# First raw Bass version of the macaron block: a three-stage software pipeline (first FFN, gated recurrent cell, second FFN) over 16 tiles of 64 steps on all five engines, with hand-written semaphores

A Trainium2 kernel in raw Bass, reviewed for correctness before it was run.

## The reference

~~~python
import numpy as np
import jax
import jax.numpy as jnp
def _softmax(x, axis=-1):
    return jax.nn.softmax(x, axis=axis)
def _gelu(x):
    return jax.nn.gelu(x, approximate=True)
def _silu(x):
    return jax.nn.silu(x)
def _sigmoid(x):
    return jax.nn.sigmoid(x)
def _layernorm(x, axis=-1, eps=1e-05):
    m = jnp.mean(x, axis=axis, keepdims=True)
    v = jnp.var(x, axis=axis, keepdims=True)
    return (x - m) / jnp.sqrt(v + eps)
def _scatter_add(tgt, idx, src, axis=0):
    return tgt.at[idx].add(src)
def _segment_sum(src, seg, n):
    return jax.ops.segment_sum(src, seg, n)
kernel_name = 'mk_macaron_d1_jaxref_r8_3f96a9'
def setup_inputs(seed: int=0):
    np.random.seed(seed)
    _w = jnp.asarray
    def _L0_attn_setup():
        import jax, jax.numpy as jnp
        import numpy as np
        B, T, D = (8, 256, 128)
        H, N = (8, 32)
        def _xavier(key, shape, fan_in, fan_out):
            lim = float(np.sqrt(6.0 / (fan_in + fan_out)))
            return jax.random.uniform(key, shape, jnp.float32, -lim, lim)
        def _reference_tuple_inner(x, W_in, W_k, W_v, W_q, W_beta, b_beta, W_out):
            b, t, d = x.shape
            h, n = b_beta.shape
            xp = jax.nn.silu(jnp.einsum('btd,ed->bte', x, W_in))
            def proj(W):
                return jnp.einsum('btd,md->btm', xp, W).reshape(b, t, h, n).transpose(1, 0, 2, 3)
            k_all = proj(W_k)
            v_all = proj(W_v)
            q_all = proj(W_q)
            beta_all = jax.nn.sigmoid(proj(W_beta) + b_beta)
            S0 = jnp.zeros((b, h, n, n), x.dtype)
            def step(S, inp):
                k, v, q, beta = inp
                kn = k / (jnp.linalg.norm(k, axis=-1, keepdims=True) + 1e-06)
                retrieved = jnp.einsum('bhij,bhj->bhi', S, kn)
                delta = v - retrieved
                S = jnp.tanh(beta[..., None] * S + delta[..., None] * kn[..., None, :])
                Sq = jnp.einsum('bhij,bhj->bhi', S, q)
                out = Sq * jax.nn.silu(Sq)
                return (S, out)
            S_final, outs = jax.lax.scan(step, S0, (k_all, v_all, q_all, beta_all))
            cell_out = outs.transpose(1, 0, 2, 3).reshape(b, t, h * n)
            y = jnp.einsum('btm,dm->btd', cell_out, W_out)
            return (y, S_final)
        key = jax.random.key(seed)
        ks = jax.random.split(key, 8)
        x = jax.random.normal(ks[0], (B, T, D), jnp.float32)
        W_in = _xavier(ks[1], (D, D), D, D)
        W_k = _xavier(ks[2], (H * N, D), N, D)
        W_v = _xavier(ks[3], (H * N, D), N, D)
        W_q = _xavier(ks[4], (H * N, D), N, D)
        W_beta = _xavier(ks[5], (H * N, D), N, D)
        b_beta = jnp.full((H, N), 2.0, jnp.float32)
        W_out = _xavier(ks[6], (D, H * N), H * N, D)
        return {'x': x, 'W_in': W_in, 'W_k': W_k, 'W_v': W_v, 'W_q': W_q, 'W_beta': W_beta, 'b_beta': b_beta, 'W_out': W_out}
    _L0_attn_in = _L0_attn_setup()
    def _L0_ffn_setup():
        import jax, jax.numpy as jnp
        import numpy as np
        TOP_K = 8
        key = jax.random.key(seed)
        ks = jax.random.split(key, 6)
        B, S, D, F, E = (2, 128, 128, 64, 64)
        x = jax.random.normal(ks[0], (B, S, D), dtype=jnp.float32)
        centroids = jax.random.normal(ks[1], (E, D), dtype=jnp.float32) * 0.05
        expert_biases = jnp.zeros((E,), dtype=jnp.float32)
        Ws_up = jax.random.normal(ks[2], (D, F), dtype=jnp.float32) / np.sqrt(D)
        Ws_down = jax.random.normal(ks[3], (F, D), dtype=jnp.float32) / np.sqrt(F)
        W_up = jax.random.normal(ks[4], (E, D, F), dtype=jnp.float32) / np.sqrt(D)
        W_down = jax.random.normal(ks[5], (E, F, D), dtype=jnp.float32) / np.sqrt(F)
        return {'x': x, 'centroids': centroids, 'expert_biases': expert_biases, 'Ws_up': Ws_up, 'Ws_down': Ws_down, 'W_up': W_up, 'W_down': W_down}
    _L0_ffn_in = _L0_ffn_setup()
    _d = {'L0_attn_x': _L0_attn_in['x'], 'L0_attn_W_in': _L0_attn_in['W_in'], 'L0_attn_W_k': _L0_attn_in['W_k'], 'L0_attn_W_v': _L0_attn_in['W_v'], 'L0_attn_W_q': _L0_attn_in['W_q'], 'L0_attn_W_beta': _L0_attn_in['W_beta'], 'L0_attn_b_beta': _L0_attn_in['b_beta'], 'L0_attn_W_out': _L0_attn_in['W_out'], 'L0_ffn_centroids': _L0_ffn_in['centroids'], 'L0_ffn_expert_biases': _L0_ffn_in['expert_biases'], 'L0_ffn_Ws_up': _L0_ffn_in['Ws_up'], 'L0_ffn_Ws_down': _L0_ffn_in['Ws_down'], 'L0_ffn_W_up': _L0_ffn_in['W_up'], 'L0_ffn_W_down': _L0_ffn_in['W_down']}
    _x0 = _d['L0_attn_x']
    _d['L0_attn_x'] = jax.random.normal(jax.random.fold_in(jax.random.key(seed), 1), (2, 1024, 128), dtype=_x0.dtype)
    del _x0
    return _d
def reference(L0_attn_x, L0_attn_W_in, L0_attn_W_k, L0_attn_W_v, L0_attn_W_q, L0_attn_W_beta, L0_attn_b_beta, L0_attn_W_out, L0_ffn_centroids, L0_ffn_expert_biases, L0_ffn_Ws_up, L0_ffn_Ws_down, L0_ffn_W_up, L0_ffn_W_down):
    def _L0_attn_ref(x, W_in, W_k, W_v, W_q, W_beta, b_beta, W_out):
        import jax, jax.numpy as jnp
        import numpy as np
        B, T, D = (8, 256, 128)
        H, N = (8, 32)
        def _xavier(key, shape, fan_in, fan_out):
            lim = float(np.sqrt(6.0 / (fan_in + fan_out)))
            return jax.random.uniform(key, shape, jnp.float32, -lim, lim)
        def _reference_tuple_inner(x, W_in, W_k, W_v, W_q, W_beta, b_beta, W_out):
            b, t, d = x.shape
            h, n = b_beta.shape
            xp = jax.nn.silu(jnp.einsum('btd,ed->bte', x, W_in))
            def proj(W):
                return jnp.einsum('btd,md->btm', xp, W).reshape(b, t, h, n).transpose(1, 0, 2, 3)
            k_all = proj(W_k)
            v_all = proj(W_v)
            q_all = proj(W_q)
            beta_all = jax.nn.sigmoid(proj(W_beta) + b_beta)
            S0 = jnp.zeros((b, h, n, n), x.dtype)
            def step(S, inp):
                k, v, q, beta = inp
                kn = k / (jnp.linalg.norm(k, axis=-1, keepdims=True) + 1e-06)
                retrieved = jnp.einsum('bhij,bhj->bhi', S, kn)
                delta = v - retrieved
                S = jnp.tanh(beta[..., None] * S + delta[..., None] * kn[..., None, :])
                Sq = jnp.einsum('bhij,bhj->bhi', S, q)
                out = Sq * jax.nn.silu(Sq)
                return (S, out)
            S_final, outs = jax.lax.scan(step, S0, (k_all, v_all, q_all, beta_all))
            cell_out = outs.transpose(1, 0, 2, 3).reshape(b, t, h * n)
            y = jnp.einsum('btm,dm->btd', cell_out, W_out)
            return (y, S_final)
        return _reference_tuple_inner(x, W_in, W_k, W_v, W_q, W_beta, b_beta, W_out)[0]
    def _L0_ffn_ref(x, centroids, expert_biases, Ws_up, Ws_down, W_up, W_down):
        import jax, jax.numpy as jnp
        import numpy as np
        TOP_K = 8
        B, S, D = x.shape
        E = centroids.shape[0]
        T = B * S
        xf = x.reshape(T, D)
        shared = jax.nn.silu(xf @ Ws_up) @ Ws_down
        aff = xf @ centroids.T
        biased = aff + expert_biases
        _, idx = jax.lax.top_k(biased, TOP_K)
        sel = jnp.take_along_axis(aff, idx, axis=1)
        w = jax.nn.sigmoid(sel)
        w = w / (jnp.sum(w, axis=-1, keepdims=True) + 1e-08)
        cw = jnp.zeros((T, E), dtype=x.dtype).at[jnp.arange(T)[:, None], idx].add(w)
        h = jax.nn.silu(jnp.einsum('td,edf->etf', xf, W_up))
        y = jnp.einsum('etf,efd->etd', h, W_down)
        routed = jnp.einsum('etd,te->td', y, cw)
        return (shared + routed).reshape(B, S, D)
    x = L0_attn_x
    x = x + 0.5 * _L0_ffn_ref(_layernorm(x, axis=-1), L0_ffn_centroids, L0_ffn_expert_biases, L0_ffn_Ws_up, L0_ffn_Ws_down, L0_ffn_W_up, L0_ffn_W_down)
    x = x + _L0_attn_ref(_layernorm(x, axis=-1), L0_attn_W_in, L0_attn_W_k, L0_attn_W_v, L0_attn_W_q, L0_attn_W_beta, L0_attn_b_beta, L0_attn_W_out)
    x = x + 0.5 * _L0_ffn_ref(_layernorm(x, axis=-1), L0_ffn_centroids, L0_ffn_expert_biases, L0_ffn_Ws_up, L0_ffn_Ws_down, L0_ffn_W_up, L0_ffn_W_down)
    return x
_drawn_inputs = setup_inputs
def setup_inputs(seed=0):
    import zlib
    import numpy as np
    out = dict(_drawn_inputs(seed))
    spreads = {'L0_attn_b_beta': (2.0, 0.2), 'L0_ffn_expert_biases': (0.0, 0.1)}
    factors = {}
    for name, (base, spread) in spreads.items():
        noise = np.random.default_rng([zlib.crc32(name.encode()), seed]).standard_normal(out[name].shape)
        drawn = base * np.exp(spread * noise) if base else spread * noise
        out[name] = jnp.asarray(drawn.astype(out[name].dtype))
    for name, factor in factors.items():
        out[name] = (out[name] * factor).astype(out[name].dtype)
    return out
~~~

## The kernel

A first version; none has passed the check yet.

The kernel runs the whole block in one program. In trip k it does the first mixture-of-experts FFN on tile k, the tanh recurrence on tile k-1 and the second FFN on tile k-2, so both FFNs share one pass over the resident expert weights. Keys and queries go through DRAM and return broadcast over partitions; a value column in `KB` against a ones column in `SR` makes one product and one reduce yield the delta. Square roots are done with `pow` on GpSimd, so ScalarE stays on Silu, Tanh and simple functions, and every hand-off between engines is a counted semaphore.

~~~python
from contextlib import ExitStack
import concourse.bass as bass
from concourse import mybir
F32 = mybir.dt.float32
ALU = mybir.AluOpType
ACT = mybir.ActivationFunctionType
AX = mybir.AxisListType
P = 128
D = 128
HEADS, N = 8, 32
M = HEADS * N
E, F = 64, 64
EC = E * F // P
B, T = 2, 1024
STEPS = 64
TILES = T // STEPS
G = 4
GRP = 16
NGRP = STEPS // GRP
RING = 32
HALF = STEPS // 2
W1 = N + 1
LN_EPS, NORM_EPS, SUM_EPS = 1e-5, 1e-6, 1e-8
CH = EC + 1
GD, GT, GA = 13, 3, 3
PD, PP, PT, PA = 9, 2, 3, 7
BCAST = 0
def macaron_program(nc, x, w_in, w_k, w_v, w_q, w_beta, b_beta, w_out, cent, ebias, ws_up, ws_down, w_up, w_down,
                    out, key_rows, query_rows):
    with ExitStack() as ctx:
        def sb(name, shape):
            return ctx.enter_context(nc.sbuf_tensor(name, shape, F32))
        def ps(name):
            return ctx.enter_context(nc.psum_tensor(name, [P, 512], F32))
        def sem(name):
            return ctx.enter_context(nc.semaphore(name))
        WU = sb("WU", [P, EC, 2, F])
        WD = sb("WD", [P, EC, D])
        WSU = sb("WSU", [P, F])
        WSD = sb("WSD", [F, D])
        CENT = sb("CENT", [P, E])
        EB = sb("EB", [P, E])
        WIN = sb("WIN", [P, D])
        WK = sb("WK", [P, M])
        WQ = sb("WQ", [P, M])
        WV = sb("WV", [P, M])
        WB = sb("WB", [P, M])
        WO = sb("WO", [P, 2, D])
        BB = sb("BB", [P, 2])
        IDENT = sb("IDENT", [P, P])
        SEL = sb("SEL", [E, E, F])
        POW = sb("POW", [P, 16])
        XA = sb("XA", [P, D])
        X1N = sb("X1N", [P, D])
        X1P = sb("X1P", [P, D])
        X2 = sb("X2", [P, D])
        OT = sb("OT", [P, D])
        XT = sb("XT", [P, 2, P])
        CT = sb("CT", [E, 2, P])
        HS = sb("HS", [P, 2, 2, P])
        HG = sb("HG", [P, 2, 2, P])
        HSH = sb("HSH", [F, 2, P])
        st = [sb(f"st{u}", [P, 6]) for u in range(3)]
        mv = [sb(f"mv{u}", [P, 2]) for u in range(3)]
        ve = [sb(f"ve{u}", [P, 1]) for u in range(3)]
        rstd = [sb(f"rstd{u}", [P, 1]) for u in range(3)]
        xn = [sb(f"xn{u}", [P, D]) for u in range(3)]
        biased = [sb(f"biased{u}", [P, E]) for u in range(2)]
        top8 = [sb(f"top8{u}", [P, 8]) for u in range(2)]
        rest = [sb(f"rest{u}", [P, E]) for u in range(2)]
        chosen = [sb(f"chosen{u}", [P, E]) for u in range(2)]
        th_aff = [sb(f"th_aff{u}", [P, E]) for u in range(2)]
        w2 = [sb(f"w2{u}", [P, E]) for u in range(2)]
        wsum = [sb(f"wsum{u}", [P, 3]) for u in range(2)]
        cw = [sb(f"cw{u}", [P, E]) for u in range(2)]
        XNT = sb("XNT", [P, P])
        XP = sb("XP", [P, P])
        KSQ = sb("KSQ", [P, M])
        KSS = sb("KSS", [P, 4, HEADS])
        KT = sb("KT", [P, HEADS, W1])
        QT = sb("QT", [P, M])
        VN = sb("VN", [P, 2, B, STEPS])
        BN = sb("BN", [P, 2, B, STEPS])
        BT = sb("BT", [P, 2, B, STEPS])
        KB = sb("KB", [P, STEPS, G, W1])
        QB = sb("QB", [P, STEPS, G, N])
        SR = sb("SR", [P, RING, G, W1])
        PR = sb("PR", [P, G, W1])
        DEL = sb("DEL", [P, G])
        WT = sb("WT", [P, G, N])
        QS = sb("QS", [P, G, N])
        UU = sb("UU", [P, G, N])
        PQ = sb("PQ", [P, STEPS, G, N])
        SQS = sb("SQS", [P, STEPS, G])
        CO = sb("CO", [P, 2, B, STEPS])
        up_ps = [ps("up0"), ps("up1")]
        acc = [ps("acc0"), ps("acc1")]
        gate_ps = ps("gate_ps")
        cell_ps = ps("cell_ps")
        kq_ps = ps("kq_ps")
        vb_ps = ps("vb_ps")
        weights_in = sem("weights_in")
        consts = sem("consts")
        x_in = sem("x_in")
        gd = [sem("gd0"), sem("gd1")]
        gp = [sem("gp0"), sem("gp1")]
        gt = [sem("gt0"), sem("gt1")]
        ga = [sem("ga0"), sem("ga1")]
        up_done, silu_done, gated, down_done = sem("up_done"), sem("silu_done"), sem("gated"), sem("down_done")
        x1_done, out_ready, out_stored = sem("x1_done"), sem("out_ready"), sem("out_stored")
        pd, pp, pt, pa = sem("pd"), sem("pp"), sem("pt"), sem("pa")
        k_stored, q_stored, kb_in, qb_in, v_placed, beta_placed = (sem(s) for s in (
            "k_stored", "q_stored", "kb_in", "qb_in", "v_placed", "beta_placed"))
        prod_done, delta_done, outer_done, u_done, s_done, bs_done, pq_done = (sem(s) for s in (
            "prod_done", "delta_done", "outer_done", "u_done", "s_done", "bs_done", "pq_done"))
        sq_done, osilu_done, co_done, y_done, x2_done = (sem(s) for s in (
            "sq_done", "osilu_done", "co_done", "y_done", "x2_done"))
        def each_iteration(eng, body):
            body(0, (True, False, False))
            body(1, (True, True, False))
            with eng.Fori(2, TILES - 1) as k:
                body(k, (True, True, True))
            body(TILES - 1, (True, True, True))
            body(TILES, (False, True, True))
            body(TILES + 1, (False, False, True))
        def g_of(h):
            return slice(2 * h, 2 * h + 2)
        NW = 15
        block = ctx.enter_context(nc.Block())
        @block.sync
        def _(sp):
            sp.dma_start(XA[0:STEPS, :], x[0, 0:STEPS, :]).then_inc(x_in, 16)
            sp.dma_start(XA[STEPS:P, :], x[1, 0:STEPS, :]).then_inc(x_in, 16)
            for dst, src in ((CENT[:], cent), (EB[:], ebias.partition_broadcast(P)), (WSU[:], ws_up), (WSD[:], ws_down),
                             (WU[:], w_up.rearrange("(c m) d f -> d c m f", m=2)),
                             (WD[:], w_down.rearrange("(c m) f d -> (m f) c d", m=2)),
                             (WIN[:], w_in), (WK[:], w_k), (WQ[:], w_q), (WV[:], w_v), (WB[:], w_beta),
                             (WO[:], w_out.rearrange("(h p) d -> p h d", h=2)),
                             (BB[:], b_beta)):
                sp.dma_start(dst, src).then_inc(weights_in, 16)
            def iteration(k, has):
                if has[0]:
                    for b in range(B):
                        if b == 0:
                            sp.wait_ge(pd, k * PD + 8)
                        dst = key_rows.rearrange("s t (b h) w -> b t h s w", b=B)[b]
                        for h in range(2):
                            sp.dma_start(dst[:, h], KT[b * STEPS:(b + 1) * STEPS, 4 * h:4 * h + 4, :]).then_inc(k_stored, 16)
                    for b in range(B):
                        if b == 0:
                            sp.wait_ge(pa, k * PA + 4)
                        dst = query_rows.rearrange("s t (b h) w -> b t h s w", b=B)[b]
                        for h in range(2):
                            sp.dma_start(dst[:, h], QT[b * STEPS:(b + 1) * STEPS, 128 * h:128 * h + 128].rearrange(
                                "t (s w) -> t s w", s=4)).then_inc(q_stored, 16)
                    sp.wait_ge(x1_done, 2 * k + 2)
                    if not isinstance(k, int) or k + 1 < TILES:
                        for b in range(B):
                            sp.dma_start(XA[b * STEPS:(b + 1) * STEPS, :],
                                         x[b, bass.ds((k + 1) * STEPS, STEPS), :]).then_inc(x_in, 16)
                if has[2]:
                    sp.wait_ge(out_ready, k - 1)
                    for b in range(B):
                        sp.dma_start(out[b, bass.ds((k - 2) * STEPS, STEPS), :],
                                     OT[b * STEPS:(b + 1) * STEPS, :]).then_inc(out_stored, 16)
                if has[0]:
                    sp.wait_ge(k_stored, 64 * (k + 1))
                    sp.wait_ge(q_stored, 64 * (k + 1))
                    for r in range(NGRP):
                        if has[1]:
                            sp.wait_ge(pq_done, (k - 1) * STEPS + GRP * (r + 1))
                        for s in range(4):
                            rows = slice(N * s, N * s + N)
                            steps = slice(GRP * r, GRP * r + GRP)
                            sp.dma_start(KB[rows, steps, :, :].rearrange("p t g w -> p (t g w)"),
                                         key_rows[s, steps].rearrange("t g w -> (t g w)").partition_broadcast(N)).then_inc(kb_in, 16)
                            sp.dma_start(QB[rows, steps, :, :].rearrange("p t g w -> p (t g w)"),
                                         query_rows[s, steps].rearrange("t g w -> (t g w)").partition_broadcast(N)).then_inc(qb_in, 16)
                    sp.wait_ge(kb_in, 64 * NGRP * (k + 1))
                    sp.wait_ge(qb_in, 64 * NGRP * (k + 1))
            each_iteration(sp, iteration)
            sp.wait_ge(out_stored, 32 * TILES)
        @block.gpsimd
        def _(pool):
            pool.memset(IDENT[:], 0.0).then_inc(consts, 1)
            pool.memset(POW[:, 0:8], -0.5)
            pool.memset(POW[:, 8:16], 0.5).then_inc(consts, 1)
            pool.wait_ge(consts, 2)
            pool.affine_select(out=IDENT[:], in_=IDENT[:], compare_op=ALU.not_equal, fill=1.0, base=0,
                               pattern=[[-1, P]], channel_multiplier=1).then_inc(consts, 1)
            pool.wait_ge(consts, 5)
            pool.tensor_copy(SEL[:], IDENT[0:E, 0:E].unsqueeze(2).to_broadcast([E, E, F])).then_inc(consts, 1)
            def iteration(k, has):
                for u, j in ((1, k - 2), (0, k)):
                    if has[2 if u else 0]:
                        pool.wait_ge(gd[u], j * GD + 3)
                        pool.tensor_tensor(rstd[u][:], ve[u][:], POW[:, 0:1], ALU.pow).then_inc(gp[u], 1)
                if has[0]:
                    pool.wait_ge(pd, k * PD + 3)
                    pool.tensor_tensor(rstd[2][:], ve[2][:], POW[:, 0:1], ALU.pow).then_inc(pp, 1)
                    pool.wait_ge(pd, k * PD + 5)
                    pool.tensor_tensor(KSS[:, 1, :], KSS[:, 0, :], POW[:, 8:16], ALU.pow).then_inc(pp, 1)
            each_iteration(pool, iteration)
        @block.tensor
        def _(pe):
            pe.wait_ge(weights_in, 16 * 13)
            pe.wait_ge(consts, 6)
            def gate_step(u, j, n):
                c = 192 * u
                if n == 1:
                    pe.wait_ge(gd[u], j * GD + 4)
                    pe.transpose(gate_ps[:, c:c + P], xn[u][:], IDENT[:]).then_inc(gt[u], 1)
                elif n == 2:
                    pe.wait_ge(ga[u], j * GA + 1)
                    pe.matmul(gate_ps[:, c + P:c + P + E], XT[:, u, :], CENT[:], start=True, stop=True).then_inc(gt[u], 1)
                elif n == 3:
                    pe.wait_ge(gd[u], j * GD + 13)
                    pe.transpose(gate_ps[0:E, c:c + P], cw[u][:], IDENT[:]).then_inc(gt[u], 1)
            def up(k, e):
                if e >= 2:
                    pe.wait_ge(silu_done, k * CH + e - 1)
                    pe.wait_ge(gated, k * EC + e - 1)
                if e < EC:
                    pe.matmul(up_ps[e % 2][:, 0:256], WU[:, e, :, :], XT[:, :, :], start=True, stop=True)
                    pe.matmul(up_ps[e % 2][:, 256:512], SEL[:, 2 * e:2 * e + 2, :],
                              CT[:, :, :], start=True, stop=True).then_inc(up_done, 1)
                else:
                    pe.matmul(up_ps[e % 2][0:F, 0:256], WSU[:], XT[:, :, :], start=True, stop=True).then_inc(up_done, 1)
            def down(k, e):
                if e < EC:
                    pe.wait_ge(gated, k * EC + e + 1)
                    for u in range(2):
                        ins = pe.matmul(acc[u][:, 0:D], HG[:, e % 2, u, :], WD[:, e, :], start=(e == 0), stop=False)
                else:
                    pe.wait_ge(silu_done, k * CH + e + 1)
                    for u in range(2):
                        ins = pe.matmul(acc[u][:, 0:D], HSH[:, u, :], WSD[:], start=False, stop=True)
                ins.then_inc(down_done, 1)
            def cell_inputs(k, n):
                if n == 1:
                    pe.wait_ge(pd, k * PD + 4)
                    pe.transpose(cell_ps[:, 384:512], xn[2][:], IDENT[:]).then_inc(pt, 1)
                elif n == 2:
                    pe.wait_ge(pa, k * PA + 1)
                    pe.matmul(gate_ps[:, 384:512], WIN[:], XNT[:], start=True, stop=True).then_inc(pt, 1)
                elif n == 3:
                    pe.wait_ge(pa, k * PA + 2)
                    pe.matmul(kq_ps[:, 0:M], XP[:], WK[:], start=True, stop=True)
                    pe.matmul(kq_ps[:, M:2 * M], XP[:], WQ[:], start=True, stop=True)
                    for h in range(2):
                        pe.matmul(vb_ps[:, P * h:P * h + P], WV[:, P * h:P * h + P], XP[:], start=True, stop=True)
                        ins = pe.matmul(vb_ps[:, M + P * h:M + P * h + P], WB[:, P * h:P * h + P], XP[:], start=True, stop=True)
                    ins.then_inc(pt, 1)
            def row_sums(j, half):
                pe.wait_ge(pq_done, j * STEPS + HALF * (half + 1))
                for c in range(N):
                    ins = pe.matmul(cell_ps[:, P * half:P * half + P],
                                    IDENT[:], PQ[:, HALF * half:HALF * half + HALF, :, c],
                                    start=(c == 0), stop=(c == N - 1))
                ins.then_inc(sq_done, 1)
            def cell_output(j):
                pe.wait_ge(co_done, j + 1)
                for h in range(2):
                    ins = pe.matmul(cell_ps[:, 256:384], CO[:, h, :, :], WO[:, h, :],
                                    start=(h == 0), stop=(h == 1))
                ins.then_inc(y_done, 1)
            def iteration(k, has):
                if has[2]:
                    cell_output(k - 2)
                for n in (1, 2, 3):
                    if has[2]:
                        gate_step(1, k - 2, n)
                    if has[0]:
                        gate_step(0, k, n)
                if has[2]:
                    pe.wait_ge(ga[1], (k - 2) * GA + 3)
                if has[0]:
                    pe.wait_ge(ga[0], k * GA + 3)
                up(k, 0)
                up(k, 1)
                for e in range(CH):
                    down(k, e)
                    if e + 2 < CH:
                        up(k, e + 2)
                if has[0]:
                    for n in (1, 2, 3):
                        cell_inputs(k, n)
                if has[1]:
                    row_sums(k - 1, 0)
                    row_sums(k - 1, 1)
            each_iteration(pe, iteration)
        @block.scalar
        def _(act):
            act.preload_act_table_set("silu_and_others")
            act.wait_ge(weights_in, 16 * 13)
            act.wait_ge(consts, 5)
            def gate_step(u, j, n):
                c = 192 * u
                if n == 1:
                    act.wait_ge(gt[u], j * GT + 1)
                    act.copy(XT[:, u, :], gate_ps[:, c:c + P]).then_inc(ga[u], 1)
                elif n == 2:
                    act.wait_ge(gt[u], j * GT + 2)
                    act.activation(th_aff[u][:], gate_ps[:, c + P:c + P + E], ACT.Tanh, scale=0.5).then_inc(ga[u], 1)
                elif n == 3:
                    act.wait_ge(gt[u], j * GT + 3)
                    act.copy(CT[:, u, :], gate_ps[0:E, c:c + P]).then_inc(ga[u], 1)
            def silu(k, e):
                act.wait_ge(up_done, k * CH + e + 1)
                if e < EC:
                    if e >= 2:
                        act.wait_ge(gated, k * EC + e - 1)
                    act.activation(HS[:, e % 2, :, :], up_ps[e % 2][:, 0:256], ACT.Silu).then_inc(silu_done, 1)
                else:
                    act.activation(HSH[:], up_ps[e % 2][0:F, 0:256], ACT.Silu).then_inc(silu_done, 1)
            def cell_inputs(k, n):
                if n == 1:
                    act.wait_ge(pt, k * PT + 1)
                    act.copy(XNT[:], cell_ps[:, 384:512]).then_inc(pa, 1)
                elif n == 2:
                    act.wait_ge(pt, k * PT + 2)
                    act.activation(XP[:], gate_ps[:, 384:512], ACT.Silu).then_inc(pa, 1)
                elif n == 3:
                    act.wait_ge(pt, k * PT + 3)
                    act.activation(KSQ[:], kq_ps[:, 0:M], ACT.Square).then_inc(pa, 1)
                elif n == 4:
                    if not isinstance(k, int) or k >= 1:
                        act.wait_ge(q_stored, 64 * k)
                    act.copy(QT[:], kq_ps[:, M:2 * M]).then_inc(pa, 1)
                elif n == 5:
                    if not isinstance(k, int) or k >= 1:
                        act.wait_ge(v_placed, NGRP * k)
                    act.copy(VN[:].rearrange("p h b t -> p (h b t)"), vb_ps[:, 0:M]).then_inc(pa, 1)
                elif n in (6, 7):
                    h = n - 6
                    if n == 6 and (not isinstance(k, int) or k >= 1):
                        act.wait_ge(beta_placed, k)
                    act.activation(BN[:, h, :, :].rearrange("p b t -> p (b t)"), vb_ps[:, M + P * h:M + P * h + P], ACT.Tanh,
                                   bias=HB[:, h:h + 1], scale=0.5).then_inc(pa, 1)
            HB = sb("HB", [P, 2])
            half_bias = sem("half_bias")
            act.mul(HB[:], BB[:], 0.5).then_inc(half_bias, 1)
            act.wait_ge(half_bias, 1)
            def decayed(j, t, h):
                act.wait_ge(s_done, j * 2 * STEPS + 2 * t + h + 1)
                for hh in range(2):
                    g = 2 * h + hh
                    ins = act.activation(QS[:, g, :], SR[:, (t - 1) % RING, g, 0:N], ACT.Identity,
                                         scale=BT[:, hh, h, t:t + 1])
                ins.then_inc(bs_done, 1)
            def new_state(j, t, h):
                act.wait_ge(u_done, j * 2 * STEPS + 2 * t + h + 1)
                act.activation(SR[:, t % RING, g_of(h), 0:N], UU[:, g_of(h), :], ACT.Tanh).then_inc(s_done, 1)
            def iteration(k, has):
                if has[2]:
                    act.wait_ge(sq_done, 2 * (k - 1))
                    act.activation(SQS[:].rearrange("p t g -> p (t g)"), cell_ps[:, 0:256], ACT.Silu).then_inc(osilu_done, 1)
                for n in (1, 2, 3):
                    if has[2]:
                        gate_step(1, k - 2, n)
                    if has[0]:
                        gate_step(0, k, n)
                for e in range(CH):
                    silu(k, e)
                if has[0]:
                    for n in range(1, PA + 1):
                        cell_inputs(k, n)
                if has[1]:
                    act.wait_ge(beta_placed, k)
                    for h in range(2):
                        decayed(k - 1, 0, h)
                    for t in range(STEPS):
                        for h in range(2):
                            new_state(k - 1, t, h)
                            if t + 1 < STEPS:
                                decayed(k - 1, t + 1, h)
            each_iteration(act, iteration)
        @block.vector
        def _(dve):
            dve.memset(SR[:], 0.0).then_inc(consts, 1)
            dve.memset(KT[:, :, N:W1], 0.0)
            dve.memset(XT[:], 0.0)
            dve.memset(CT[:], 0.0).then_inc(consts, 1)
            dve.wait_ge(consts, 5)
            dve.memset(SR[:, :, :, N:W1], 1.0).then_inc(s_done, 2)
            dve.wait_ge(weights_in, 16 * 13)
            def steady():
                dve.wait_ge(consts, 5)
            def normalise(u, src, n, done, per, j):
                if n == 1:
                    dve.bn_stats(st[u][:], src).then_inc(done, 1)
                elif n == 2:
                    steady()
                    dve.wait_ge(done, j * per + 1)
                    dve.bn_aggr(mv[u][:], st[u][:]).then_inc(done, 1)
                elif n == 3:
                    dve.wait_ge(done, j * per + 2)
                    dve.tensor_scalar(ve[u][:], mv[u][:, 1:2], LN_EPS, None, ALU.add).then_inc(done, 1)
                elif n == 4:
                    dve.tensor_scalar(xn[u][:], src, mv[u][:, 0:1], rstd[u][:], ALU.subtract, ALU.mult).then_inc(done, 1)
            def gate_step(u, j, n):
                src, done = (X2 if u else XA)[:], gd[u]
                c = 192 * u
                if n == 1:
                    if u:
                        dve.wait_ge(x2_done, j + 1)
                    else:
                        dve.wait_ge(x_in, 32 * (j + 1))
                if n == 4:
                    dve.wait_ge(gp[u], j + 1)
                if n <= 4:
                    normalise(u, src, n, done, GD, j)
                elif n == 5:
                    dve.wait_ge(gt[u], j * GT + 2)
                    dve.tensor_tensor(biased[u][:], gate_ps[:, c + P:c + P + E], EB[:], ALU.add).then_inc(done, 1)
                elif n == 6:
                    steady()
                    dve.wait_ge(done, j * GD + 5)
                    dve.max(top8[u][:], biased[u][:]).then_inc(done, 1)
                elif n == 7:
                    steady()
                    dve.wait_ge(done, j * GD + 6)
                    dve.match_replace(rest[u][:], top8[u][:], biased[u][:], -3.0e38).then_inc(done, 1)
                elif n == 8:
                    dve.wait_ge(done, j * GD + 7)
                    dve.tensor_tensor(chosen[u][:], rest[u][:], biased[u][:], ALU.not_equal).then_inc(done, 1)
                elif n == 9:
                    dve.wait_ge(ga[u], j * GA + 2)
                    dve.wait_ge(done, j * GD + 8)
                    dve.scalar_tensor_tensor(w2[u][:], th_aff[u][:], 1.0, chosen[u][:], ALU.add, ALU.mult).then_inc(done, 1)
                elif n == 10:
                    dve.wait_ge(done, j * GD + 9)
                    dve.tensor_reduce(wsum[u][:, 0:1], w2[u][:], AX.X, ALU.add).then_inc(done, 1)
                elif n == 11:
                    dve.wait_ge(done, j * GD + 10)
                    dve.tensor_scalar(wsum[u][:, 1:2], wsum[u][:, 0:1], 0.5, SUM_EPS, ALU.mult, ALU.add).then_inc(done, 1)
                elif n == 12:
                    dve.wait_ge(done, j * GD + 11)
                    dve.reciprocal(wsum[u][:, 2:3], wsum[u][:, 1:2]).then_inc(done, 1)
                elif n == 13:
                    dve.wait_ge(done, j * GD + 12)
                    dve.tensor_scalar(cw[u][:], w2[u][:], wsum[u][:, 2:3], 0.5, ALU.mult, ALU.mult).then_inc(done, 1)
            def gate(k, e):
                dve.wait_ge(silu_done, k * CH + e + 1)
                if e >= 2:
                    dve.wait_ge(down_done, k * CH + e - 1)
                dve.tensor_tensor(HG[:, e % 2, :, :].rearrange("p u t -> p (u t)"), HS[:, e % 2, :, :].rearrange("p u t -> p (u t)"),
                                  up_ps[e % 2][:, 256:512], ALU.mult).then_inc(gated, 1)
            def ffn_sums(k, has):
                dve.wait_ge(down_done, (k + 1) * CH)
                if has[0]:
                    if not isinstance(k, int) or k >= 1:
                        dve.tensor_copy(X1P[:], X1N[:]).then_inc(x1_done, 1)
                    else:
                        dve.memset(X1P[:], 0.0).then_inc(x1_done, 1)
                    dve.wait_ge(x1_done, 2 * k + 1)
                    dve.scalar_tensor_tensor(X1N[:], acc[0][:, 0:D], 0.5, XA[:], ALU.mult, ALU.add).then_inc(x1_done, 1)
                if has[2]:
                    if not isinstance(k, int) or k > 2:
                        dve.wait_ge(out_stored, 32 * (k - 2))
                    dve.scalar_tensor_tensor(OT[:], acc[1][:, 0:D], 0.5, X2[:], ALU.mult, ALU.add).then_inc(out_ready, 1)
            def cell_inputs(k, n):
                if n == 1:
                    dve.wait_ge(x1_done, 2 * k + 2)
                if n == 4:
                    dve.wait_ge(pp, k * PP + 1)
                if n <= 4:
                    normalise(2, X1N[:], n, pd, PD, k)
                elif n == 5:
                    dve.wait_ge(pa, k * PA + 3)
                    dve.tensor_reduce(KSS[:, 0, :], KSQ[:].rearrange("p (h n) -> p h n", h=HEADS), AX.X, ALU.add).then_inc(pd, 1)
                elif n == 6:
                    dve.wait_ge(pp, k * PP + 2)
                    dve.tensor_scalar(KSS[:, 2, :], KSS[:, 1, :], NORM_EPS, -1.0, ALU.add, ALU.mult).then_inc(pd, 1)
                elif n == 7:
                    dve.wait_ge(pd, k * PD + 6)
                    dve.reciprocal(KSS[:, 3, :], KSS[:, 2, :]).then_inc(pd, 1)
                elif n == 8:
                    if not isinstance(k, int) or k >= 1:
                        dve.wait_ge(k_stored, 64 * k)
                    dve.wait_ge(pd, k * PD + 7)
                    dve.tensor_tensor(KT[:, :, 0:N], kq_ps[:, 0:M].rearrange("p (h n) -> p h n", h=HEADS),
                                      KSS[:, 3, :].unsqueeze(2).to_broadcast([P, HEADS, N]), ALU.mult).then_inc(pd, 1)
                elif n == 9:
                    dve.wait_ge(pa, k * PA + 7)
                    dve.tensor_scalar(BN[:], BN[:], 0.5, 0.5, ALU.mult, ALU.add).then_inc(pd, 1)
            def place(k):
                dve.wait_ge(pd, k * PD + 9)
                dve.tensor_copy(BT[:], BN[:]).then_inc(beta_placed, 1)
                for r in range(NGRP):
                    dve.wait_ge(kb_in, 64 * (NGRP * k + r + 1))
                    for b in range(B):
                        steps = slice(GRP * r, GRP * r + GRP)
                        ins = dve.tensor_copy(KB[:, steps, 2 * b:2 * b + 2, N], VN[:, :, b, steps].rearrange("p h t -> p t h"))
                    ins.then_inc(v_placed, 1)
            def n_of(j, t, h):
                return j * 2 * STEPS + 2 * t + h + 1
            def prod(j, t, h):
                if h == 0 and t % GRP == 0:
                    dve.wait_ge(v_placed, NGRP * j + t // GRP + 1)
                dve.wait_ge(s_done, n_of(j, t, h))
                dve.tensor_tensor(PR[:, g_of(h), :], SR[:, (t - 1) % RING, g_of(h), :], KB[:, t, g_of(h), :],
                                  ALU.mult).then_inc(prod_done, 1)
            def delta(j, t, h):
                dve.wait_ge(prod_done, n_of(j, t, h))
                dve.tensor_reduce(DEL[:, g_of(h)], PR[:, g_of(h), :], AX.X, ALU.add).then_inc(delta_done, 1)
            def outer(j, t, h):
                dve.wait_ge(delta_done, n_of(j, t, h))
                dve.tensor_tensor(WT[:, g_of(h), :], KB[:, t, g_of(h), 0:N],
                                  DEL[:, g_of(h)].unsqueeze(2).to_broadcast([P, 2, N]), ALU.mult).then_inc(outer_done, 1)
            def add(j, t, h):
                dve.wait_ge(outer_done, n_of(j, t, h))
                dve.wait_ge(bs_done, n_of(j, t, h))
                dve.tensor_tensor(UU[:, g_of(h), :], QS[:, g_of(h), :], WT[:, g_of(h), :], ALU.subtract).then_inc(u_done, 1)
            def times_q(j, t):
                if t == 0:
                    dve.wait_ge(qb_in, 64 * NGRP * (j + 1))
                if t % HALF == 0 and (not isinstance(j, int) or j >= 1):
                    dve.wait_ge(sq_done, 2 * (j - 1) + t // HALF + 1)
                dve.wait_ge(s_done, n_of(j, t, 1) + 2)
                dve.tensor_tensor(PQ[:, t, :, :], SR[:, t % RING, :, 0:N], QB[:, t, :, :], ALU.mult).then_inc(pq_done, 1)
            def iteration(k, has):
                if has[2]:
                    j = k - 2
                    dve.wait_ge(osilu_done, j + 1)
                    dve.tensor_tensor(CO[:].rearrange("p h b t -> p t b h"), SQS[:].rearrange("p t (b h) -> p t b h", b=B),
                                      cell_ps[:, 0:256].rearrange("p (t b h) -> p t b h", b=B, h=2), ALU.mult).then_inc(co_done, 1)
                    dve.wait_ge(y_done, j + 1)
                    x1 = X1N if isinstance(k, int) and k > TILES else X1P
                    dve.tensor_tensor(X2[:], cell_ps[:, 256:384], x1[:], ALU.add).then_inc(x2_done, 1)
                for n in range(1, GD + 1):
                    if has[2]:
                        gate_step(1, k - 2, n)
                    if has[0]:
                        gate_step(0, k, n)
                for e in range(EC):
                    gate(k, e)
                ffn_sums(k, has)
                if has[0]:
                    for n in range(1, PD + 1):
                        cell_inputs(k, n)
                if has[1]:
                    j = k - 1
                    for t in range(STEPS):
                        prod(j, t, 0)
                        if t:
                            add(j, t - 1, 1)
                        delta(j, t, 0)
                        outer(j, t, 0)
                        if t:
                            times_q(j, t - 1)
                        prod(j, t, 1)
                        add(j, t, 0)
                        delta(j, t, 1)
                        outer(j, t, 1)
                    add(j, STEPS - 1, 1)
                    times_q(j, STEPS - 1)
                if has[0]:
                    place(k)
            each_iteration(dve, iteration)
def kernel(L0_attn_x, L0_attn_W_in, L0_attn_W_k, L0_attn_W_v, L0_attn_W_q, L0_attn_W_beta, L0_attn_b_beta, L0_attn_W_out,
           L0_ffn_centroids, L0_ffn_expert_biases, L0_ffn_Ws_up, L0_ffn_Ws_down, L0_ffn_W_up, L0_ffn_W_down):
    import numpy as np
    import concourse.bacc as bacc
    from concourse.bass_utils import run_bass_kernel_spmd
    nc = bacc.Bacc("TRN2", target_bir_lowering=False, num_devices=1)
    laid_out = {
        "x": L0_attn_x, "w_in": L0_attn_W_in.T, "w_k": L0_attn_W_k.T, "w_v": L0_attn_W_v.T, "w_q": L0_attn_W_q.T,
        "w_beta": L0_attn_W_beta.T, "b_beta": L0_attn_b_beta.reshape(2, P).T, "w_out": L0_attn_W_out.T, "cent": L0_ffn_centroids.T,
        "ebias": L0_ffn_expert_biases, "ws_up": L0_ffn_Ws_up, "ws_down": L0_ffn_Ws_down, "w_up": L0_ffn_W_up,
        "w_down": L0_ffn_W_down,
    }
    arrays, args = {}, []
    for name, a in laid_out.items():
        a = np.ascontiguousarray(a)
        arrays[f"in_{name}"] = a
        args.append(nc.dram_tensor(f"in_{name}", a.shape, F32, kind="ExternalInput").ap())
    args.append(nc.dram_tensor("out_y", (B, T, D), F32, kind="ExternalOutput").ap())
    args.append(nc.dram_tensor("key_rows", (4, STEPS, G, W1), F32, kind="Internal").ap())
    args.append(nc.dram_tensor("query_rows", (4, STEPS, G, N), F32, kind="Internal").ap())
    macaron_program(nc, *args)
    r = run_bass_kernel_spmd(nc, [arrays], core_ids=[0])
    return r.results[0]["out_y"]
~~~

## The check

The check is the build for the chip, then a run in the instruction-level simulator with its race detector on. The run must end, and the outputs must be finite and agree with the reference within bounds. The ways it can end:

A. it passes
B. a data race: two accesses to the same memory (SBUF, PSUM or DRAM) that nothing orders, a PSUM bank conflict among them
C. a semaphore race: a wait that different increments can meet, or an increment or clear that is not ordered with a wait and can change what the wait sees
D. deadlock or hang: instructions wait on each other for ever, whether the build finds the cycle, the simulator stops, or the run times out
E. NaN or inf turns up in an output or on the way
F. wrong values: finite, but they differ from the reference by more than the check allows
G. a read of memory that was never written or still holds another tile's data, or an access out of bounds
H. the build refuses the kernel: no space, an operand or instruction that the hardware rules do not allow, or a check of the builder such as low-precision accumulation
I. the chip stops the program with an error

## The review, before the run

**Space.** SBUF comes to roughly 195 KiB per partition: `KB`, `QB`, `PQ` and `SR` take about 113 KiB, and `WU`, `WD` and `SEL` take 48 KiB. That fits. The eight PSUM tensors fill exactly eight banks.

**Setup semaphore.** `consts` has two producers. Pool adds 1 after the IDENT memset, the second POW memset, the affine_select and the SEL copy. VectorE adds 1 after the `SR` memset and 1 after the `CT` memset.
- The waits for 5 are sound, because the sixth increment (SEL) itself sits behind `pool.wait_ge(consts, 5)`. The wait for 6 needs all of them.
- `pool.wait_ge(consts, 2)` is not sound. It is meant for Pool's own two memsets, but {IDENT, POW}, {IDENT, SR} and {SR, CT} all reach 2.
- Neither VectorE increment is ordered with that wait. The 4224-element SR memset probably finishes later, but only timing says so.

**Key loads.** SP issues 16 KB DMAs per tile on one `kb_in`, 64 counts per group. In trip 0 nothing separates the groups. VectorE waits for partial totals with `dve.wait_ge(kb_in, 64 * (NGRP * k + r + 1))`.
- For r = 0..2, completions of a later group can supply the count. The Trainium skill's DMA page says that DMAs on one queue are not ordered in completion and that in-flight transfers should not share a semaphore.
- VectorE then writes column N of `KB`, which the DMA also writes, with zeros from `KT`. A late DMA would erase v.
- `qb_in`, `k_stored`, `q_stored`, `x_in` and `weights_in` are only awaited at full totals, so they are safe.

**PSUM banks.** `gate_ps` holds both gate streams and the cell input in one bank.
- From trip 2, PE transposes u=0 into columns 0:128 while ScalarE may still be copying columns 192:320 for u=1. Only the per-stream `gt`/`ga` waits exist.
- Already in trip 0, the Tanh on ScalarE and the `biased` add on VectorE both start at `gt` = 2 and read the same columns. The skill's PSUM page counts read against read as a collision.
- In `kq_ps`, the `QT` copy and the `KT` product are likewise unordered.
- `up_ps`, `acc`, `vb_ps` and `cell_ps` are ordered by `silu_done`/`gated`, `down_done`/`gd`, `pa` and `co_done`/`y_done`/`pa`.

**Recurrence counts.** `s_done` starts at 2 from the ones memset. `new_state(t,h)` raises it to 2t+h+3, which is what `prod(t+1,h)`, `decayed(t+1,h)` and `times_q(t)` await.
- `u_done` order (t-1,1), (t,0) matches `n_of`, and `bs_done` matches too. There is no cycle.
- Slot 31 carries state across tiles, since 63 % 32 = 31.
- Reuse of `PQ` is held by `sq_done`, and reuse of `KB`/`QB` by `pq_done`.

**FFN ring.** `up` at e waits for silu and gate of e-2, `HG` waits for down e-2, and `HS` waits for gate e-2. `CH` = 33 and `EC` = 32 are used consistently. The unused halves of `XT` and `CT` are zeroed before trips 0 and 1.

**Edges.** `X1P` against `X1N` is right at trips 16 and 17. `beta_placed`, `v_placed`, `out_stored` and `out_ready` match over all 18 trips. No deadlock found.

**Maths and layout.** `KT` is -kn, so the reduce gives v - retrieved, and `QS - WT` adds delta·kn. Head = 4h+s agrees across `key_rows`, `VN`, `BT` and `WO`. Sigmoid through Tanh is correct. A top-8 near-tie could flip, but rarely.

**Build risk.** `act.activation(HS[:, e % 2, :, :], up_ps[e % 2][:, 0:256], ACT.Silu)` pairs a 3-D output with a 2-D input, where similar lines flatten. `pow` as a tensor_tensor on Pool is also unproved here.

**Least trust.** `pool.wait_ge(consts, 2)` comes first in time, with the partial `kb_in` waits later, at the end of VectorE's trip 0. Both are waits that different increments can meet. The `gate_ps` sharing is the rival.

A 4%, B 28%, C 47%, D 3%, E 1%, F 4%, G 2%, H 10%, I 1%

Forecast: C.

## The result

The version failed with a semaphore race.

~~~text
SemaphoreRace: Pool (I-351) waits for semaphore $101 consts >= 2, which can be met by Pool (I-345) (incremented it to 1), DVE (I-6003) (incremented it to 2) and also by DVE (I-6003) (incremented it to 2), DVE (I-6006) (incremented it to 4): on hardware the wait may pass after either.
~~~

## The repair

A later version passed the same check. Against the failing version:

~~~diff
--- before.py
+++ after.py
@@ -72,7 +72,7 @@
         th_aff = [sb(f"th_aff{u}", [P, E]) for u in range(2)]
         w2 = [sb(f"w2{u}", [P, E]) for u in range(2)]
         wsum = [sb(f"wsum{u}", [P, 3]) for u in range(2)]
-        cw = [sb(f"cw{u}", [P, E]) for u in range(2)]
+        cw = [sb(f"cw{u}", [P, P]) for u in range(2)]
         XNT = sb("XNT", [P, P])
         XP = sb("XP", [P, P])
         KSQ = sb("KSQ", [P, M])
@@ -95,12 +95,12 @@
         CO = sb("CO", [P, 2, B, STEPS])
         up_ps = [ps("up0"), ps("up1")]
         acc = [ps("acc0"), ps("acc1")]
-        gate_ps = ps("gate_ps")
         cell_ps = ps("cell_ps")
         kq_ps = ps("kq_ps")
         vb_ps = ps("vb_ps")
+        gate_ps = [ps("gate_ps"), vb_ps]
         weights_in = sem("weights_in")
-        consts = sem("consts")
+        pool_consts, dve_consts = sem("pool_consts"), sem("dve_consts")
         x_in = sem("x_in")
         gd = [sem("gd0"), sem("gd1")]
         gp = [sem("gp0"), sem("gp1")]
@@ -109,12 +109,14 @@
         up_done, silu_done, gated, down_done = sem("up_done"), sem("silu_done"), sem("gated"), sem("down_done")
         x1_done, out_ready, out_stored = sem("x1_done"), sem("out_ready"), sem("out_stored")
         pd, pp, pt, pa = sem("pd"), sem("pp"), sem("pt"), sem("pa")
-        k_stored, q_stored, kb_in, qb_in, v_placed, beta_placed = (sem(s) for s in (
-            "k_stored", "q_stored", "kb_in", "qb_in", "v_placed", "beta_placed"))
+        k_stored, q_stored, v_placed, beta_placed = (sem(s) for s in ("k_stored", "q_stored", "v_placed", "beta_placed"))
+        kb_in = [sem(f"kb_in{r}") for r in range(NGRP)]
+        qb_in = [sem(f"qb_in{r}") for r in range(NGRP)]
         prod_done, delta_done, outer_done, u_done, s_done, bs_done, pq_done = (sem(s) for s in (
             "prod_done", "delta_done", "outer_done", "u_done", "s_done", "bs_done", "pq_done"))
         sq_done, osilu_done, co_done, y_done, x2_done = (sem(s) for s in (
             "sq_done", "osilu_done", "co_done", "y_done", "x2_done"))
+        carried = sem("carried")
         def each_iteration(eng, body):
             body(0, (True, False, False))
             body(1, (True, True, False))
@@ -154,12 +156,14 @@
                             sp.dma_start(dst[:, h], QT[b * STEPS:(b + 1) * STEPS, 128 * h:128 * h + 128].rearrange(
                                 "t (s w) -> t s w", s=4)).then_inc(q_stored, 16)
                     sp.wait_ge(x1_done, 2 * k + 2)
+                    sp.sem_inc(carried, 1)
                     if not isinstance(k, int) or k + 1 < TILES:
                         for b in range(B):
                             sp.dma_start(XA[b * STEPS:(b + 1) * STEPS, :],
                                          x[b, bass.ds((k + 1) * STEPS, STEPS), :]).then_inc(x_in, 16)
                 if has[2]:
                     sp.wait_ge(out_ready, k - 1)
+                    sp.sem_inc(carried, 1)
                     for b in range(B):
                         sp.dma_start(out[b, bass.ds((k - 2) * STEPS, STEPS), :],
                                      OT[b * STEPS:(b + 1) * STEPS, :]).then_inc(out_stored, 16)
@@ -173,23 +177,25 @@
                             rows = slice(N * s, N * s + N)
                             steps = slice(GRP * r, GRP * r + GRP)
                             sp.dma_start(KB[rows, steps, :, :].rearrange("p t g w -> p (t g w)"),
-                                         key_rows[s, steps].rearrange("t g w -> (t g w)").partition_broadcast(N)).then_inc(kb_in, 16)
+                                         key_rows[s, steps].rearrange("t g w -> (t g w)").partition_broadcast(N)).then_inc(kb_in[r], 16)
                             sp.dma_start(QB[rows, steps, :, :].rearrange("p t g w -> p (t g w)"),
-                                         query_rows[s, steps].rearrange("t g w -> (t g w)").partition_broadcast(N)).then_inc(qb_in, 16)
-                    sp.wait_ge(kb_in, 64 * NGRP * (k + 1))
-                    sp.wait_ge(qb_in, 64 * NGRP * (k + 1))
+                                         query_rows[s, steps].rearrange("t g w -> (t g w)").partition_broadcast(N)).then_inc(qb_in[r], 16)
+                    for r in range(NGRP):
+                        sp.wait_ge(kb_in[r], 64 * (k + 1))
+                        sp.wait_ge(qb_in[r], 64 * (k + 1))
+                    sp.sem_inc(carried, 1)
             each_iteration(sp, iteration)
             sp.wait_ge(out_stored, 32 * TILES)
         @block.gpsimd
         def _(pool):
-            pool.memset(IDENT[:], 0.0).then_inc(consts, 1)
+            pool.memset(IDENT[:], 0.0).then_inc(pool_consts, 1)
             pool.memset(POW[:, 0:8], -0.5)
-            pool.memset(POW[:, 8:16], 0.5).then_inc(consts, 1)
-            pool.wait_ge(consts, 2)
+            pool.memset(POW[:, 8:16], 0.5).then_inc(pool_consts, 1)
+            pool.wait_ge(pool_consts, 2)
             pool.affine_select(out=IDENT[:], in_=IDENT[:], compare_op=ALU.not_equal, fill=1.0, base=0,
-                               pattern=[[-1, P]], channel_multiplier=1).then_inc(consts, 1)
-            pool.wait_ge(consts, 5)
-            pool.tensor_copy(SEL[:], IDENT[0:E, 0:E].unsqueeze(2).to_broadcast([E, E, F])).then_inc(consts, 1)
+                               pattern=[[-1, P]], channel_multiplier=1).then_inc(pool_consts, 1)
+            pool.wait_ge(pool_consts, 3)
+            pool.tensor_copy(SEL[:], IDENT[0:E, 0:E].unsqueeze(2).to_broadcast([E, E, F])).then_inc(pool_consts, 1)
             def iteration(k, has):
                 for u, j in ((1, k - 2), (0, k)):
                     if has[2 if u else 0]:
@@ -204,18 +210,18 @@
         @block.tensor
         def _(pe):
             pe.wait_ge(weights_in, 16 * 13)
-            pe.wait_ge(consts, 6)
+            pe.wait_ge(pool_consts, 4)
+            pe.wait_ge(dve_consts, 2)
             def gate_step(u, j, n):
-                c = 192 * u
                 if n == 1:
                     pe.wait_ge(gd[u], j * GD + 4)
-                    pe.transpose(gate_ps[:, c:c + P], xn[u][:], IDENT[:]).then_inc(gt[u], 1)
+                    pe.transpose(gate_ps[u][:, 0:P], xn[u][:], IDENT[:]).then_inc(gt[u], 1)
                 elif n == 2:
                     pe.wait_ge(ga[u], j * GA + 1)
-                    pe.matmul(gate_ps[:, c + P:c + P + E], XT[:, u, :], CENT[:], start=True, stop=True).then_inc(gt[u], 1)
+                    pe.matmul(gate_ps[u][:, P:P + E], XT[:, u, :], CENT[:], start=True, stop=True).then_inc(gt[u], 1)
                 elif n == 3:
                     pe.wait_ge(gd[u], j * GD + 13)
-                    pe.transpose(gate_ps[0:E, c:c + P], cw[u][:], IDENT[:]).then_inc(gt[u], 1)
+                    pe.transpose(gate_ps[u][:, 0:P], cw[u][:], IDENT[:]).then_inc(gt[u], 1)
             def up(k, e):
                 if e >= 2:
                     pe.wait_ge(silu_done, k * CH + e - 1)
@@ -242,7 +248,7 @@
                     pe.transpose(cell_ps[:, 384:512], xn[2][:], IDENT[:]).then_inc(pt, 1)
                 elif n == 2:
                     pe.wait_ge(pa, k * PA + 1)
-                    pe.matmul(gate_ps[:, 384:512], WIN[:], XNT[:], start=True, stop=True).then_inc(pt, 1)
+                    pe.matmul(gate_ps[0][:, 384:512], WIN[:], XNT[:], start=True, stop=True).then_inc(pt, 1)
                 elif n == 3:
                     pe.wait_ge(pa, k * PA + 2)
                     pe.matmul(kq_ps[:, 0:M], XP[:], WK[:], start=True, stop=True)
@@ -293,18 +299,17 @@
         def _(act):
             act.preload_act_table_set("silu_and_others")
             act.wait_ge(weights_in, 16 * 13)
-            act.wait_ge(consts, 5)
+            act.wait_ge(dve_consts, 2)
             def gate_step(u, j, n):
-                c = 192 * u
                 if n == 1:
                     act.wait_ge(gt[u], j * GT + 1)
-                    act.copy(XT[:, u, :], gate_ps[:, c:c + P]).then_inc(ga[u], 1)
+                    act.copy(XT[:, u, :], gate_ps[u][:, 0:P]).then_inc(ga[u], 1)
                 elif n == 2:
                     act.wait_ge(gt[u], j * GT + 2)
-                    act.activation(th_aff[u][:], gate_ps[:, c + P:c + P + E], ACT.Tanh, scale=0.5).then_inc(ga[u], 1)
+                    act.activation(th_aff[u][:], gate_ps[u][:, P:P + E], ACT.Tanh, scale=0.5).then_inc(ga[u], 1)
                 elif n == 3:
                     act.wait_ge(gt[u], j * GT + 3)
-                    act.copy(CT[:, u, :], gate_ps[0:E, c:c + P]).then_inc(ga[u], 1)
+                    act.copy(CT[:, u, :], gate_ps[u][0:E, 0:P]).then_inc(ga[u], 1)
             def silu(k, e):
                 act.wait_ge(up_done, k * CH + e + 1)
                 if e < EC:
@@ -319,7 +324,7 @@
                     act.copy(XNT[:], cell_ps[:, 384:512]).then_inc(pa, 1)
                 elif n == 2:
                     act.wait_ge(pt, k * PT + 2)
-                    act.activation(XP[:], gate_ps[:, 384:512], ACT.Silu).then_inc(pa, 1)
+                    act.activation(XP[:], gate_ps[0][:, 384:512], ACT.Silu).then_inc(pa, 1)
                 elif n == 3:
                     act.wait_ge(pt, k * PT + 3)
                     act.activation(KSQ[:], kq_ps[:, 0:M], ACT.Square).then_inc(pa, 1)
@@ -377,21 +382,23 @@
             each_iteration(act, iteration)
         @block.vector
         def _(dve):
-            dve.memset(SR[:], 0.0).then_inc(consts, 1)
+            dve.memset(SR[:], 0.0).then_inc(dve_consts, 1)
             dve.memset(KT[:, :, N:W1], 0.0)
             dve.memset(XT[:], 0.0)
-            dve.memset(CT[:], 0.0).then_inc(consts, 1)
-            dve.wait_ge(consts, 5)
+            for u in range(2):
+                dve.memset(cw[u][:, E:P], 0.0)
+            dve.memset(CT[:], 0.0).then_inc(dve_consts, 1)
+            dve.wait_ge(dve_consts, 1)
             dve.memset(SR[:, :, :, N:W1], 1.0).then_inc(s_done, 2)
             dve.wait_ge(weights_in, 16 * 13)
             def steady():
-                dve.wait_ge(consts, 5)
+                dve.sem_inc(carried, 1)
             def normalise(u, src, n, done, per, j):
                 if n == 1:
                     dve.bn_stats(st[u][:], src).then_inc(done, 1)
                 elif n == 2:
+                    dve.wait_ge(done, j * per + 1)
                     steady()
-                    dve.wait_ge(done, j * per + 1)
                     dve.bn_aggr(mv[u][:], st[u][:]).then_inc(done, 1)
                 elif n == 3:
                     dve.wait_ge(done, j * per + 2)
@@ -400,7 +407,6 @@
                     dve.tensor_scalar(xn[u][:], src, mv[u][:, 0:1], rstd[u][:], ALU.subtract, ALU.mult).then_inc(done, 1)
             def gate_step(u, j, n):
                 src, done = (X2 if u else XA)[:], gd[u]
-                c = 192 * u
                 if n == 1:
                     if u:
                         dve.wait_ge(x2_done, j + 1)
@@ -411,21 +417,20 @@
                 if n <= 4:
                     normalise(u, src, n, done, GD, j)
                 elif n == 5:
-                    dve.wait_ge(gt[u], j * GT + 2)
-                    dve.tensor_tensor(biased[u][:], gate_ps[:, c + P:c + P + E], EB[:], ALU.add).then_inc(done, 1)
+                    dve.wait_ge(ga[u], j * GA + 2)
+                    dve.tensor_tensor(biased[u][:], gate_ps[u][:, P:P + E], EB[:], ALU.add).then_inc(done, 1)
                 elif n == 6:
+                    dve.wait_ge(done, j * GD + 5)
                     steady()
-                    dve.wait_ge(done, j * GD + 5)
                     dve.max(top8[u][:], biased[u][:]).then_inc(done, 1)
                 elif n == 7:
+                    dve.wait_ge(done, j * GD + 6)
                     steady()
-                    dve.wait_ge(done, j * GD + 6)
                     dve.match_replace(rest[u][:], top8[u][:], biased[u][:], -3.0e38).then_inc(done, 1)
                 elif n == 8:
                     dve.wait_ge(done, j * GD + 7)
                     dve.tensor_tensor(chosen[u][:], rest[u][:], biased[u][:], ALU.not_equal).then_inc(done, 1)
                 elif n == 9:
-                    dve.wait_ge(ga[u], j * GA + 2)
                     dve.wait_ge(done, j * GD + 8)
                     dve.scalar_tensor_tensor(w2[u][:], th_aff[u][:], 1.0, chosen[u][:], ALU.add, ALU.mult).then_inc(done, 1)
                 elif n == 10:
@@ -439,7 +444,7 @@
                     dve.reciprocal(wsum[u][:, 2:3], wsum[u][:, 1:2]).then_inc(done, 1)
                 elif n == 13:
                     dve.wait_ge(done, j * GD + 12)
-                    dve.tensor_scalar(cw[u][:], w2[u][:], wsum[u][:, 2:3], 0.5, ALU.mult, ALU.mult).then_inc(done, 1)
+                    dve.tensor_scalar(cw[u][:, 0:E], w2[u][:], wsum[u][:, 2:3], 0.5, ALU.mult, ALU.mult).then_inc(done, 1)
             def gate(k, e):
                 dve.wait_ge(silu_done, k * CH + e + 1)
                 if e >= 2:
@@ -478,6 +483,7 @@
                 elif n == 8:
                     if not isinstance(k, int) or k >= 1:
                         dve.wait_ge(k_stored, 64 * k)
+                    dve.wait_ge(pa, k * PA + 4)
                     dve.wait_ge(pd, k * PD + 7)
                     dve.tensor_tensor(KT[:, :, 0:N], kq_ps[:, 0:M].rearrange("p (h n) -> p h n", h=HEADS),
                                       KSS[:, 3, :].unsqueeze(2).to_broadcast([P, HEADS, N]), ALU.mult).then_inc(pd, 1)
@@ -488,7 +494,7 @@
                 dve.wait_ge(pd, k * PD + 9)
                 dve.tensor_copy(BT[:], BN[:]).then_inc(beta_placed, 1)
                 for r in range(NGRP):
-                    dve.wait_ge(kb_in, 64 * (NGRP * k + r + 1))
+                    dve.wait_ge(kb_in[r], 64 * (k + 1))
                     for b in range(B):
                         steps = slice(GRP * r, GRP * r + GRP)
                         ins = dve.tensor_copy(KB[:, steps, 2 * b:2 * b + 2, N], VN[:, :, b, steps].rearrange("p h t -> p t h"))
@@ -513,8 +519,8 @@
                 dve.wait_ge(bs_done, n_of(j, t, h))
                 dve.tensor_tensor(UU[:, g_of(h), :], QS[:, g_of(h), :], WT[:, g_of(h), :], ALU.subtract).then_inc(u_done, 1)
             def times_q(j, t):
-                if t == 0:
-                    dve.wait_ge(qb_in, 64 * NGRP * (j + 1))
+                if t % GRP == 0:
+                    dve.wait_ge(qb_in[t // GRP], 64 * (j + 1))
                 if t % HALF == 0 and (not isinstance(j, int) or j >= 1):
                     dve.wait_ge(sq_done, 2 * (j - 1) + t // HALF + 1)
                 dve.wait_ge(s_done, n_of(j, t, 1) + 2)
~~~

## Which parts matter

Each of these was run through the same check:

- only the part of the repair at lines 393 to 428 (from `steady()`) of the failing version: was refused by the build ("IndexError: too many indices for AP: access pattern is 1-dimensional, but 2 were indexed /   line 558, in _: each_iteration(dve, iteration) /   line 119, in each_iteration: body(0, (True, False, False))")
- the repair without its part at lines 442 to 517 (from `dve.tensor_scalar(cw[u][:], w2[u][:], wsum[u][:, 2:3], 0.5, ALU.mult, `) of the failing version: was refused by the build ("AssertionError: tensor_scalar free size mismatch: AP[0] has 128 elements per partition, AP[1] has 64 elements per partition /   line 565, in _: each_iteration(dve, iteration) /   line 121, in each_iteration: body(0, (True, False, False))")

## Why

**The fault.** One semaphore, `consts`, collects setup increments from two engines, and one of its waits can be met by more than one set of them. On Pool:

`pool.memset(IDENT[:], 0.0).then_inc(consts, 1)`
`pool.memset(POW[:, 8:16], 0.5).then_inc(consts, 1)`
`pool.wait_ge(consts, 2)`

On VectorE, with nothing ordering them against that wait:

`dve.memset(SR[:], 0.0).then_inc(consts, 1)`
`dve.memset(CT[:], 0.0).then_inc(consts, 1)`

The wait is meant for Pool's own two counted memsets. Four increments can arrive before it passes, and several pairs of them reach 2.

**The message.** The four VectorE memsets stand in the order `SR`, `KT`, `XT`, `CT`. I-6003 and I-6006 are three apart, which fits `SR` and `CT`; I-345 fits the IDENT memset. The first set is then {IDENT, SR} and the second {SR, CT}. In the second, no Pool increment is needed at all.

The printed values run 1 (IDENT), 2 (SR) and 4 (CT). The step to 3 is not printed. The second POW memset is the natural candidate, because it carries Pool's next increment after IDENT and stands before the affine_select.

**Why the other waits differ.** Before SEL there are exactly five increments, and SEL itself stands behind `pool.wait_ge(consts, 5)`. So a wait for 5 can be met by only one set, and a wait for 6 needs all six. The wait for 2 is the only one on `consts` that different sets can meet.

**What removes it.** The repair replaces the semaphore with `pool_consts, dve_consts = sem("pool_consts"), sem("dve_consts")`.
- `pool.wait_ge(pool_consts, 2)` can now be met only by Pool's two counted memsets, since Pool's third increment stands behind it.
- `pool.wait_ge(pool_consts, 3)` then needs the affine_select.
- PE waits for both totals, 4 and 2.
- Of the two, ScalarE waits only for `dve_consts`, and VectorE's setup wait becomes `dve.wait_ge(dve_consts, 1)`. Neither reads `IDENT`, `POW` or `SEL`, so dropping Pool's share loses no order.

This cures the fault: each count again means the events it was written for.

**What has nothing to do with this message.**
- `kb_in` and `qb_in` become one semaphore per group. The old `dve.wait_ge(kb_in, 64 * (NGRP * k + r + 1))` was a partial wait of the same family, on DMAs.
- `gate_ps` is split over two banks, `biased` waits on `ga` instead of `gt`, and `KT` gains `dve.wait_ge(pa, k * PA + 4)`. These separate or order PSUM accesses.
- `cw` is widened and its second half zeroed, so the third transpose writes all 128 partitions.
- `carried` is incremented on SP and VectorE, and no shown line waits on it.

The failing run reported one error, so whether any of these would have failed next is not run.

**The runs of parts.** Neither isolates the fault; both were refused by the build because a part was cut from lines it depends on.
- Lines 393 to 428 alone use `gate_ps[u][:, P:P + E]` while `gate_ps` is still a single tensor, which accounts for the IndexError.
- Without lines 442 to 517, `cw[u][:]` has 128 columns against 64 in `w2`, as the assertion says.

Splitting `consts` with its waits, and nothing else, should remove this message: not run. The evidence does not settle why `cw` was widened, what `carried` is for, or whether the split alone would pass the whole check.

## On a chip

The wait could pass early on a chip, but harm from this one looks unlikely. The affine_select touches only `IDENT`, partition by partition, and the Trainium skill's GPSIMD page says that each core finishes its own share of one instruction before starting the next; the later waits at 5 and 6 still need the full sets. That is inference from the page and the code, and the page does not say outright that a core's own writes have landed by then; no run on a chip is shown.

## The review in hindsight

The review was right in letter and line. The deciding step was listing every producer of `consts` and asking which pairs reach 2: "{IDENT, POW}, {IDENT, SR} and {SR, CT} all reach 2". The tool names the last two.

One guess beside it did not hold: "The 4224-element SR memset probably finishes later, but only timing says so." The message gives the SR increment as the one that brought the count to 2. The conclusion did not rest on that guess.

The build risks it raised were false alarms as far as shown. The failing version reached the race detector, and the repaired one passed with the `HS` activation and the Pool `pow` unchanged. Its two other suspects, the partial `kb_in` waits and the shared `gate_ps` bank, were both rewritten in the repair, but no run shows either failing.

## What to carry to other kernels

For each semaphore, list every increment and its engine, then test each wait below the total: can another set of increments reach that count? A wait for everything, or one whose extra increments all stand behind the wait itself, has only one answer. A partial wait on a semaphore fed by two unordered engines can have several, and one semaphore per producer removes that source of doubt. Transfers in flight together need a stricter check, since one queue does not order their completion: ask the question for each group in flight, not for each engine.
